# A change to a kernel

A Trainium2 kernel in raw Bass for eight cores. Each change is traced through the code before it is run; then its result is given, and at the end why.

## The inputs

From the reference program:

~~~python
kernel_name = 'mk_adaln_d1_jaxref_r4_36fe0e'
_drawn_inputs = setup_inputs
def setup_inputs(seed: int=0):
    np.random.seed(seed)
    _w = jnp.asarray
    def _L0_attn_setup():
        import jax, jax.numpy as jnp
        import numpy as np
        B, S, H_DIM = (2, 512, 512)
        N_HEADS, D_HEAD = (16, 128)
        key = jax.random.key(seed)
        k1, k2, k3 = jax.random.split(key, 3)
        x = jax.random.normal(k1, (B, S, H_DIM), dtype=jnp.float32)
        w_qkv = jax.random.normal(k2, (H_DIM, 3 * N_HEADS * D_HEAD), dtype=jnp.float32) * 0.02
        w_o = jax.random.normal(k3, (N_HEADS * D_HEAD, H_DIM), dtype=jnp.float32) * 0.02
        return {'x': x, 'w_qkv': w_qkv, 'w_o': w_o}
    _L0_attn_in = _L0_attn_setup()
    def _L0_ffn_setup():
        import jax, jax.numpy as jnp
        import numpy as np
        DIM = 512
        HID = 1408
        ZERO_POINT = 128.0
        def _qlinear(x, wq, scale):
            W = (wq.astype(jnp.float32) - ZERO_POINT) * scale[:, None]
            return jnp.einsum('bsd,hd->bsh', x, W)
        key = jax.random.key(seed)
        ks = jax.random.split(key, 7)
        B, S = (4, 512)
        sg = jax.random.uniform(ks[1], (HID,)) * (0.02 / np.sqrt(DIM)) + 0.0001
        su = jax.random.uniform(ks[3], (HID,)) * (0.02 / np.sqrt(DIM)) + 0.0001
        sd = jax.random.uniform(ks[5], (DIM,)) * (0.02 / np.sqrt(HID)) + 0.0001
        return {'x': jax.random.normal(ks[0], (B, S, DIM), dtype=jnp.float32), 'wq_gate': jax.random.randint(ks[2], (HID, DIM), 0, 64, dtype=jnp.int32), 's_gate': sg, 'wq_up': jax.random.randint(ks[4], (HID, DIM), 0, 64, dtype=jnp.int32), 's_up': su, 'wq_down': jax.random.randint(ks[6], (DIM, HID), 0, 64, dtype=jnp.int32), 's_down': sd}
    _L0_ffn_in = _L0_ffn_setup()
    _L0_c = _w((lambda *s: np.random.randn(*s).astype(np.float32) * 0.05)(8, 512))
    _L0_wmod = _w((lambda *s: np.random.randn(*s).astype(np.float32) * 0.05)(512, 6 * 512) * 512 ** (-0.5))
    _d = {'L0_attn_x': _L0_attn_in['x'], 'L0_attn_w_qkv': _L0_attn_in['w_qkv'], 'L0_attn_w_o': _L0_attn_in['w_o'], 'L0_ffn_wq_gate': _L0_ffn_in['wq_gate'], 'L0_ffn_s_gate': _L0_ffn_in['s_gate'], 'L0_ffn_wq_up': _L0_ffn_in['wq_up'], 'L0_ffn_s_up': _L0_ffn_in['s_up'], 'L0_ffn_wq_down': _L0_ffn_in['wq_down'], 'L0_ffn_s_down': _L0_ffn_in['s_down'], 'L0_c': _L0_c, 'L0_wmod': _L0_wmod}
    _x0 = _d['L0_attn_x']
    _d['L0_attn_x'] = jax.random.normal(jax.random.fold_in(jax.random.key(seed), 1), (8, 512, 512), dtype=_x0.dtype)
    del _x0
    return _d
def setup_inputs(seed=0):
    import zlib
    import numpy as np
    out = dict(_drawn_inputs(seed))
    spreads = {}
    factors = {'L0_ffn_s_gate': 8.0, 'L0_ffn_s_up': 8.0, 'L0_ffn_s_down': 8.0}
    for name, (base, spread) in spreads.items():
        noise = np.random.default_rng([zlib.crc32(name.encode()), seed]).standard_normal(out[name].shape)
        drawn = base * np.exp(spread * noise) if base else spread * noise
        out[name] = jnp.asarray(drawn.astype(out[name].dtype))
    for name, factor in factors.items():
        out[name] = (out[name] * factor).astype(out[name].dtype)
    return out
~~~

## The kernel

This version passes the check below. Parts that the changes do not touch are left out, as marked.

~~~python
import concourse.bass as bass
from concourse import mybir
from contextlib import ExitStack
B, S, D = 8, 512, 512
HEADS, DH = 16, 128
HID = 1408
P = 128
KT = D // P
ST = S // P
HT = HID // P
HALF = S // 2
GROUP = 4
SLOTS = 2 * GROUP
LAST = HEADS - 1
RAW = 4
SPARE = 2
WO_RAW = 3
ZERO_POINT = 128.0
EPS = 1e-5
NARROW = 2.0 ** 24
SCALE = float(DH) ** -0.5
RSQRT_SEED = float(0x5F1FFFF9)
RSQRT_A, RSQRT_B = 0.703952253, 2.38924456
HALLEY = 0.375 * RSQRT_A
WARM_UP = 44
SPREAD = 96
HI, LO = 0, 1
SHIFT, SCALE1 = 0, 1
DVE_COLS = (1, 2, 3)
ROW_GA, ROW_SB, ROW_CB, ROW_GB = range(4)
GATE_A, GATE_B = 0, 1
BANK_K, BANK_QV, BANK_E, BANK_SUM = 4, 5, 6, 7
BANK_WIDE = 4
BANK_PART = 4
AHEAD = 4
PIECES = [(t, slice(0, D)) for t in range(ST - 1)] + [(ST - 1, slice(0, D // 2)), (ST - 1, slice(D // 2, D))]
POOL_ADDS, DVE_ADDS = (0, 3), (1, 2, 4)
SP_STORES, ACT_STORES = (0, 2, 4), (1, 3)
WO_IN_UNIT = {2: [0, 1], 3: [2, 3], **{u: [u] for u in range(4, LAST - 1)}, LAST - 1: [LAST - 1, LAST]}
PART_UNIT = {ROW_GA: -1, ROW_SB: 5, ROW_CB: 7, ROW_GB: 9}
PART_OF = {u: r for r, u in PART_UNIT.items()}
PROJECTED = LAST - 1 - GROUP
FOLD_FROM = 1
F = P // 2
FIRST_CHECK = 4
FIRST_LOAD = 2
CHECKED = [HT - 1 - c for c in range(HT)]
def adaln_block(nc, x, wqkv, wo, wffn, scale_gate, scale_up, scale_down, c, wmod_cols, wmod_rows, out):
    f32, f32r, i32 = mybir.dt.float32, mybir.dt.float32r, mybir.dt.int32
    ALU, ACT, AX = mybir.AluOpType, mybir.ActivationFunctionType, mybir.AxisListType
    ctx = ExitStack()
    with ctx:
        def sb(name, shape, dt):
            return ctx.enter_context(nc.sbuf_tensor(name, shape, dt))
        def sem(name):
            return ctx.enter_context(nc.semaphore(name))
        def as_f32(ap):
            return ap.bitcast(f32)
# ... lines 59 to 76 left out
        gates = sb("gates", [P, 2, D], f32)
        sd_row = sb("sd_row", [P, D], f32)
        ident = sb("ident", [P, P], f32)
        ones_r = sb("ones_r", [P, P], f32r)
        ones = sb("ones", [P, 1], f32)
        neg_zero = sb("neg_zero", [P, 1], f32)
        shift_scale0 = sb("shift_scale0", [P, 2], f32)
        cT = sb("cT", [P, KT], f32)
        cS = sb("cS", [P, KT], f32)
        mod1 = sb("mod1", [P, KT, 2], f32)
        mod2 = sb("mod2", [P, 2, KT], f32)
        sg_col = sb("sg_col", [P, HT], f32)
        su_col = sb("su_col", [P, HT], f32)
        neg_max = sb("neg_max", [P, ST], f32)
        row_sum = sb("row_sum", [P, ST], f32)
        inv_sum = sb("inv_sum", [P, ST], f32)
        squares = sb("squares", [P, HT], f32)
        square_max = sb("square_max", [P, 1], f32)
        wide = sb("wide", [P, 1], f32)
# ... lines 96 to 107 left out
        part, gate_sign = silu[:, 0, :], silu[:, 1, :]
# ... lines 109 to 113 left out
        row_in = [staged[:, 2 * KT * D:3 * KT * D].rearrange("p (j n) -> p j n", j=KT), hF, hF, hF]
        ps = [ctx.enter_context(nc.psum_tensor(f"bank{i}", [P, 512], f32)) for i in range(8)]
# ... lines 116 to 118 left out
        d_cols = [sem(f"d_cols{k}") for k in range(KT)]
        d_row = [sem(f"d_row{r}") for r in range(4)]
        d_wqk = [sem(f"d_wqk{i}") for i in range(2)]
        d_wv = [sem(f"d_wv{i}") for i in range(2)]
        d_w0 = [sem(f"d_w0_{a}") for a in "qkv"]
        d_wo = [sem(f"d_wo{i}") for i in range(WO_RAW)]
        d_int = [sem(f"d_int{i}") for i in range(RAW)]
        d_spare = [sem(f"d_spare{i}") for i in range(SPARE)]
        d_out = [sem(f"d_out{n}") for n in range(len(PIECES))]
        s_const, s_ones, s_cs = sem("s_const"), sem("s_ones"), sem("s_cs")
        s_colpart, s_cols, s_mod1 = sem("s_colpart"), sem("s_cols"), sem("s_mod1")
        s_part, s_parthi, s_partlo, s_row, s_guard, s_rowdone = (sem("s_part"), sem("s_parthi"), sem("s_partlo"),
                                                                 sem("s_row"), sem("s_guard"), sem("s_rowdone"))
        s_chain, s_xn, s_shift, s_xn_act = sem("s_chain"), sem("s_xn"), sem("s_shift"), sem("s_xn_act")
        s_xT, s_hF, s_hhi = sem("s_xT"), sem("s_hF"), sem("s_hhi")
        s_hlo_dve, s_hlo_pool = sem("s_hlo_dve"), sem("s_hlo_pool")
        s_wqkhi, s_wqklo, s_wvhi, s_wvlo = sem("s_wqkhi"), sem("s_wqklo"), sem("s_wvhi"), sem("s_wvlo")
        s_w0hi = sem("s_w0hi")
        s_wogate, s_wohi, s_wolo = sem("s_wogate"), sem("s_wohi"), sem("s_wolo")
# ... lines 138 to 153 left out
        DVE_LO = [(0, 1, 2, 3), (0, 3), (0, 2, 3)]
        POOL_LO = [[k for k in range(KT) if k not in ks] for ks in DVE_LO]
        def item(which, k):
            return KT * which + k
        def int_loads(tile):
            return sum(1 for t in CHECKED if t % RAW == tile % RAW)
        def ffn_raw(t):
            slot = t if t < RAW + SPARE else t - RAW - SPARE
            return raw[:, slot, :] if slot < RAW else spare[:, slot - RAW, :]
        def wait_ffn_raw(engine, t):
            if t < RAW:
                engine.wait_ge(d_int[t], 16 * int_loads(t))
            elif t < RAW + SPARE:
                engine.wait_ge(d_spare[t - RAW], 16)
            elif t < 2 * RAW + SPARE:
                engine.wait_ge(d_int[t - RAW - SPARE], 16 * (int_loads(t - RAW - SPARE) + 1))
            else:
                engine.wait_ge(d_spare[t - 2 * RAW - SPARE], 32)
        def store(engine, n):
            t, cols = PIECES[n]
            if n in POOL_ADDS:
                engine.wait_ge(s_fin_pool, POOL_ADDS.index(n) + 1)
            else:
                engine.wait_ge(s_fin_dve, DVE_ADDS.index(n) + 1)
            engine.dma_start(out_v[t, :, cols], res[:, t, cols]).then_inc(d_out[n], 16)
        def e_done(group):
            return ST * (group + 1)
        def ffn_weights(t, part_, p):
            if t % AHEAD < 2:
                return w_hl[:, t % AHEAD, p, part_ * D:(part_ + 1) * D]
            if t % AHEAD == 2:
                return (q_hl, k_hl, sum_hl)[part_][:, p, :]
            return wo_hl[:, part_, p, :]
        def probs(u, j):
            return prob[:, j, :] if u == LAST and j < 2 else ps[j][:, :]
        def folds(u):
            return FOLD_FROM <= u < LAST
        def bank_cols(k):
            return 6 + k % 2
        def bank_v(h):
            return BANK_QV if h else BANK_E
        def gate_bank(t):
            return 2 * (t - 2) if t in (2, 3) else 4 + t % 2
        def up_bank(t):
            return 2 * (t - 2) + 1 if t in (2, 3) else 6 + t % 2
        def banks_before(t):
            return t - 4 if t < 6 else t - 2
        def transposed(half, k):
            if half == 0:
                return ps[k // 2][:, k % 2 * HALF:(k % 2 + 1) * HALF]
            return ps[4 + k][:, HALF:S]
        @block.sync
        def _(sp):
            def load_w0(a):
                sp.dma_start(wqkv_raw[:, 0, a, :, :], wqkv[0, :, a, :, :]).then_inc(d_w0[a], 16)
            def load_wqk(h):
                if h >= 2:
                    sp.wait_ge(s_wqklo, 2 * (h - 1))
                sp.dma_start(wqkv_raw[:, h % 2, 0:2, :, :], wqkv[h, :, 0:2, :, :]).then_inc(d_wqk[h % 2], 16)
            def load_wv(h):
                if h >= 2:
                    sp.wait_ge(s_wvlo, h - 1)
                sp.dma_start(wqkv_raw[:, h % 2, 2, :, :], wqkv[h, :, 2, :, :]).then_inc(d_wv[h % 2], 16)
            def load_wo(h):
                sp.dma_start(wo_raw[:, h % WO_RAW, :], wo[h * DH:(h + 1) * DH, :]).then_inc(d_wo[h % WO_RAW], 16)
            def load_int(tile):
                sp.dma_start(raw[:, tile % RAW, :], wffn[tile, :, :]).then_inc(d_int[tile % RAW], 16)
            def load_row(r):
                sp.dma_start(row_in[r][:, :, :], wmod_rows[r, :, :, :]).then_inc(d_row[r], 16)
            for t in range(ST):
                sp.dma_start(res[:, t, :], x_v[t, :, :]).then_inc(d_x[t], 16)
            for k in range(KT):
                sp.dma_start(cols_in[:, k, :, :, :], wmod_cols[k, :, :, :, :]).then_inc(d_cols[k], 16)
                if k == 2:
                    load_w0(0)
            load_w0(1)
            load_w0(2)
            load_row(ROW_GA)
            load_wqk(1)
            load_wv(1)
            load_wqk(2)
            load_wv(2)
            load_wqk(3)
            for h in range(WO_RAW):
                load_wo(h)
            load_row(ROW_SB)
            sp.dma_start(sg_col[:, :], scale_gate).then_inc(d_scale, 16)
            sp.dma_start(su_col[:, :], scale_up).then_inc(d_scale, 16)
            sp.dma_start(sd_row[:, :], scale_down.partition_broadcast(P)).then_inc(d_scale, 16)
            for u in range(HEADS):
                if u + 4 < HEADS:
                    load_wqk(u + 4)
                if u + 3 < HEADS:
                    load_wv(u + 3)
                if u in PART_OF and ROW_SB <= PART_OF[u] < ROW_GB:
                    sp.wait_ge(s_part, KT * (PART_OF[u] + 1))
                    load_row(PART_OF[u] + 1)
                for h in WO_IN_UNIT.get(u, []):
                    if h + WO_RAW < HEADS:
                        sp.wait_ge(s_wolo, h + 1)
                        load_wo(h + WO_RAW)
                n = u - FIRST_LOAD
                if n == 0:
                    sp.wait_ge(s_cols, KT)
                    sp.wait_ge(s_part, KT)
                if RAW <= n < HT:
                    sp.wait_ge(s_square, n - RAW + 1)
                if 0 <= n < HT:
                    load_int(CHECKED[n])
            sp.wait_ge(s_wqklo, 2 * HEADS)
            sp.wait_ge(s_wvlo, HEADS)
            for t in range(RAW, RAW + SPARE):
                sp.dma_start(ffn_raw(t), wffn[t, :, :]).then_inc(d_spare[t - RAW], 16)
            for t in range(RAW + SPARE, HT):
                before = t - RAW - SPARE
                sp.wait_ge(s_guhi, 2 * (before + 1))
                sp.wait_ge(s_dhi, before + 1)
                sp.wait_ge(s_gulo, 2 * (before + 1))
                sp.wait_ge(s_dlo, before + 1)
                if before < RAW:
                    sp.dma_start(ffn_raw(t), wffn[t, :, :]).then_inc(d_int[before], 16)
                else:
                    sp.dma_start(ffn_raw(t), wffn[t, :, :]).then_inc(d_spare[before - RAW], 16)
            for n in SP_STORES:
                store(sp, n)
            for n in range(len(PIECES)):
                sp.wait_ge(d_out[n], 16)
        @block.gpsimd
        def _(pool):
            pool.memset(ones[:, :], 1.0).then_inc(s_const, 1)
            pool.memset(neg_zero[:, :], -ZERO_POINT).then_inc(s_const, 1)
            pool.memset(shift_scale0[:, SHIFT:SHIFT + 1], 0.0).then_inc(s_const, 1)
            pool.memset(shift_scale0[:, SCALE1:SCALE1 + 1], 1.0).then_inc(s_const, 1)
            pool.memset(ident[:, :], 0.0).then_inc(s_const, 1)
            pool.wait_ge(s_const, 5)
            pool.affine_select(out=ident[:, :], in_=ident[:, :], compare_op=ALU.not_equal, fill=1.0, base=0,
                               pattern=[[-1, P]], channel_multiplier=1).then_inc(s_const, 1)
            def split_part(h, a):
                cols = slice(a * D, (a + 1) * D)
                return pool.tensor_tensor(w_hl[:, h % 2, LO, cols],
                                          wqkv_raw[:, h % 2, a, :, :].rearrange("p k n -> p (k n)"),
                                          as_f32(w_hl[:, h % 2, HI, cols]), ALU.subtract)
            def split_wqk(h, parts=(0, 1)):
                for a in parts:
                    pool.wait_ge(s_wqkhi, 2 * h - 1)
                    split_part(h, a).then_inc(s_wqklo, 1)
            def split_wv(h):
                pool.wait_ge(s_wvhi, h + 1)
                split_part(h, 2).then_inc(s_wvlo, 1)
            def gate_wo(h):
                pool.wait_ge(s_rowdone, 1)
                pool.wait_ge(d_wo[h % WO_RAW], 16 * (h // WO_RAW + 1))
                pool.tensor_tensor(wo_raw[:, h % WO_RAW, :], wo_raw[:, h % WO_RAW, :], gates[:, GATE_A, :], ALU.mult).then_inc(s_wogate, 1)
            def split_wo(h):
                pool.wait_ge(s_wohi, h + 1)
                pool.tensor_tensor(wo_hl[:, h % SLOTS, LO, :], wo_raw[:, h % WO_RAW, :], as_f32(wo_hl[:, h % SLOTS, HI, :]),
                                   ALU.subtract).then_inc(s_wolo, 1)
            def v_lo(u):
                pool.wait_ge(s_vhi, u + 1)
                pool.tensor_tensor(v_hl[:, u % SLOTS, LO, :], v_sum[:, :], as_f32(v_hl[:, u % SLOTS, HI, :]),
                                   ALU.subtract).then_inc(s_vlo, 1)
            def split_h(which, cols):
                for k in POOL_LO[which]:
                    pool.wait_ge(s_hhi, item(which, k) + 1)
                    pool.tensor_tensor(hT_hl[:, LO, k, cols], hF[:, k, cols], as_f32(hT_hl[:, HI, k, cols]),
                                       ALU.subtract).then_inc(s_hlo_pool, 1)
            for a in range(2):
                pool.wait_ge(d_w0[a], 16)
                pool.tensor_copy(w_hl[:, 0, HI, a * D:(a + 1) * D],
                                 wqkv_raw[:, 0, a, :, :].rearrange("p k n -> p (k n)")).then_inc(s_w0hi, 1)
                pool.wait_ge(s_w0hi, a + 1)
                split_part(0, a).then_inc(s_wqklo, 1)
            split_wv(0)
            split_wqk(1)
            for u in range(LAST):
# ... lines 329 to 337 left out
                if not folds(u):
                    pool.wait_ge(s_sumhi, u + 1)
                    pool.tensor_tensor(sum_hl[:, LO, :], prob_sum[:, :], as_f32(sum_hl[:, HI, :]), ALU.subtract).then_inc(s_sumlo, 1)
                for h in heads:
                    split_wo(h)
# ... lines 343 to 345 left out
            for n in POOL_ADDS:
                t, cols = PIECES[n]
                pool.wait_ge(s_gated, n + 1)
                pool.tensor_tensor(res[:, t, cols], res[:, t, cols], down[:, t, cols], ALU.add).then_inc(s_fin_pool, 1)
        @block.scalar
        def _(act):
            act.dma_start(cT[:, :], c).then_inc(d_c, 16)
            act.preload_act_table(ACT.Silu)
            act.wait_ge(d_c, 16)
            act.activation(cS[:, :], cT[:, :], ACT.Silu).then_inc(s_cs, 1)
            act.preload_act_table(ACT.Exp)
            act.wait_ge(s_const, 6)
            act.activation(ones_r[:, :], ident[:, :], ACT.Copy, scale=0.0, bias=1.0).then_inc(s_ones, 1)
            def wv_hi0():
                act.wait_ge(d_w0[2], 16)
                act.activation(w_hl[:, 0, HI, 2 * D:3 * D], wqkv_raw[:, 0, 2, :, :].rearrange("p k n -> p (k n)"),
                               ACT.Copy).then_inc(s_wvhi, 1)
            def wqk_hi(h):
                act.wait_ge(d_wqk[h % 2], 16 * ((h + 1) // 2))
                if h >= 2:
                    act.wait_ge(s_k, h - 1)
                act.activation(w_hl[:, h % 2, HI, 0:2 * D],
                               wqkv_raw[:, h % 2, 0:2, :, :].rearrange("p a k n -> p (a k n)"), ACT.Copy).then_inc(s_wqkhi, 2)
            def wv_hi(h):
                act.wait_ge(d_wv[h % 2], 16 * ((h + 1) // 2))
                if h >= 2:
                    act.wait_ge(s_v, h - 1)
                act.activation(w_hl[:, h % 2, HI, 2 * D:3 * D],
                               wqkv_raw[:, h % 2, 2, :, :].rearrange("p k n -> p (k n)"), ACT.Copy).then_inc(s_wvhi, 1)
            def wo_hi(h):
                act.wait_ge(s_wogate, h + 1)
                if h >= SLOTS:
                    act.wait_ge(s_e, e_done(h // GROUP - 2))
                act.activation(wo_hl[:, h % SLOTS, HI, :], wo_raw[:, h % WO_RAW, :], ACT.Copy).then_inc(s_wohi, 1)
            def q_hi(h):
                act.wait_ge(s_q, h + 1)
                act.activation(q_hl[:, HI, :], ps[BANK_QV][:, :], ACT.Copy, scale=SCALE).then_inc(s_qhi, 1)
            def k_hi(h):
                act.wait_ge(s_k, h + 1)
                act.activation(k_hl[:, HI, :], ps[BANK_K][:, :], ACT.Copy).then_inc(s_khi, 1)
            def exps(u):
                if u:
                    act.wait_ge(s_psum, u)
                if u == LAST:
                    act.wait_ge(s_fold, LAST - FOLD_FROM)
                for j in range(ST):
                    act.wait_ge(s_max, ST * u + j + 1)
                    act.activation(probs(u, j), ps[j][:, :], ACT.Exp, bias=neg_max[:, j:j + 1],
                                   accum_out=row_sum[:, j:j + 1]).then_inc(s_prob, 1)
            def upper_half(u):
                act.wait_ge(s_psum, u + 1)
                if u > FOLD_FROM:
                    act.wait_ge(s_fold, u - FOLD_FROM)
                act.activation(upper, ps[ST - 1][F:P, :], ACT.Copy).then_inc(s_upper, 1)
            def sum_hi(u):
                if u:
                    act.wait_ge(s_sum, u)
                if folds(u):
                    act.wait_ge(s_fold, u - FOLD_FROM + 1)
                    act.activation(sum_hl[0:F, HI, :], ps[ST - 1][0:F, :], ACT.Copy).then_inc(s_sumhi, 1)
                else:
                    act.wait_ge(s_psum, u + 1)
                    act.activation(sum_hl[:, HI, :], prob_sum[:, :], ACT.Copy).then_inc(s_sumhi, 1)
            def v_copy(u):
                act.wait_ge(s_v, u + 1)
                if u:
                    act.wait_ge(s_vsum, u)
                act.activation(v_raw[:, :], ps[bank_v(u)][:, :], ACT.Copy).then_inc(s_vraw, 1)
            def v_hi(u):
                act.wait_ge(s_vsum, u + 1)
                if u >= SLOTS:
                    act.wait_ge(s_e, e_done(u // GROUP - 2))
                act.activation(v_hl[:, u % SLOTS, HI, :], v_sum[:, :], ACT.Copy).then_inc(s_vhi, 1)
            def part_hi(n):
                act.wait_ge(s_part, KT * ((ROW_GA, ROW_GB)[n] + 1))
                act.activation(part_hl[:, HI, :], part, ACT.Copy).then_inc(s_parthi, 1)
            def square(n):
                tile = CHECKED[n]
                loads = sum(1 for t in CHECKED[:n + 1] if t % RAW == tile % RAW)
                act.wait_ge(d_int[tile % RAW], 16 * loads)
                keep = tile < RAW
                if keep:
                    act.wait_ge(s_part, 4 * KT)
                act.activation(squared if keep else as_f32(raw[:, tile % RAW, :]), raw[:, tile % RAW, :], ACT.Square,
                               bias=neg_zero[:, :], accum_out=squares[:, n:n + 1]).then_inc(s_square, 1)
            def modulate(k, cols, in_, shift, scale):
                act.activation(hF[:, k, cols], in_, ACT.Identity, scale=scale, bias=shift).then_inc(s_hF, 1)
            def modulate_half(half):
                cols = slice(half * HALF, (half + 1) * HALF)
                for k in range(KT):
                    act.wait_ge(s_xT, KT + 2 * half + k // 2 + 1)
                    modulate(k, cols, transposed(half, k), mod2[:, SHIFT, k:k + 1], mod2[:, SCALE1, k:k + 1])
# ... lines 438 to 454 left out
            def down_weights(t):
                if t >= AHEAD:
                    act.wait_ge(s_down, t - AHEAD + 1)
                elif t == 2:
                    act.wait_ge(s_sum, HEADS)
                act.activation(ffn_weights(t, 2, HI), ffn_raw(t)[:, 2 * D:3 * D], ACT.Copy,
                               bias=-ZERO_POINT).then_inc(s_dhi, 1)
# ... lines 462 to 530 left out
        def _(dve):
            chain = [0]
            def steps_done():
                dve.wait_ge(s_chain, chain[0])
            def count(ins):
                ins.then_inc(s_chain, 1)
                chain[0] += 1
            def link(ins):
                count(ins)
                steps_done()
            def ln_stats(t):
                count(dve.bn_stats(bn[:, t, :], res[:, t, :]))
# ... lines 543 to 558 left out
            def normalise(t):
                dve.tensor_scalar(xn[:, t, :], res[:, t, :], mv[:, t, 0:1], rstd[:, t:t + 1],
                                  ALU.subtract, ALU.mult).then_inc(s_xn, 1)
            def h_hi(which, cols, k):
                dve.wait_ge(s_hF, item(which, k) + 1)
                dve.tensor_copy(hT_hl[:, HI, k, cols], hF[:, k, cols]).then_inc(s_hhi, 1)
            def h_lo(which, cols, k):
                dve.wait_ge(s_hhi, item(which, k) + 1)
                dve.tensor_tensor(hT_hl[:, LO, k, cols], hF[:, k, cols], as_f32(hT_hl[:, HI, k, cols]),
                                  ALU.subtract).then_inc(s_hlo_dve, 1)
            def split_h(which, cols):
                for pair in ((0, 1), (2, 3)):
                    for k in pair:
                        h_hi(which, cols, k)
                    for k in pair:
                        if k in DVE_LO[which]:
                            h_lo(which, cols, k)
            def maxima(u):
                for j in range(ST):
                    dve.wait_ge(s_score, ST * u + j + 1)
                    dve.tensor_reduce(neg_max[:, j:j + 1], ps[j][:, :], AX.X, ALU.max, negate=True).then_inc(s_max, 1)
            def sum_probs(u, between=None):
                dve.wait_ge(s_prob, ST * u + ST)
                dve.reciprocal(inv_sum[:, :], row_sum[:, :]).then_inc(s_inv, 1)
# ... lines 583 to 596 left out
            def sum_last():
# ... lines 598 to 600 left out
                dve.wait_ge(s_inv, ST * LAST + 1)
                dve.tensor_scalar(ps[2][:, :], ps[2][:, :], inv_sum[:, 2:3], None, ALU.mult).then_inc(s_inv, 1)
                dve.wait_ge(s_inv, ST * LAST + 2)
                dve.scalar_tensor_tensor(prob_sum[:, :], prob[:, 0, :], inv_sum[:, 0:1], ps[2][:, :],
                                         ALU.mult, ALU.add).then_inc(s_inv, 1)
                dve.wait_ge(s_inv, ST * LAST + 3)
                dve.scalar_tensor_tensor(ps[3][:, :], ps[3][:, :], inv_sum[:, 3:4], prob_sum[:, :],
                                         ALU.mult, ALU.add).then_inc(s_inv, 1)
                dve.wait_ge(s_inv, ST * LAST + 4)
                dve.scalar_tensor_tensor(prob_sum[:, :], prob[:, 1, :], inv_sum[:, 1:2], ps[3][:, :],
                                         ALU.mult, ALU.add).then_inc(s_psum, 1)
            def fold(u):
                dve.wait_ge(s_upper, u - FOLD_FROM + 1)
                dve.tensor_tensor(ps[ST - 1][0:F, :], ps[ST - 1][0:F, :], upper, ALU.add).then_inc(s_fold, 1)
            def sum_lo(u):
                dve.wait_ge(s_sumhi, u + 1)
                dve.tensor_tensor(sum_hl[F:P, HI, :], ps[ST - 1][0:F, :], as_f32(sum_hl[0:F, HI, :]),
                                  ALU.subtract).then_inc(s_sumlo, 1)
            def q_lo(h):
                dve.wait_ge(s_qhi, h + 1)
                dve.scalar_tensor_tensor(q_hl[:, LO, :], ps[BANK_QV][:, :], SCALE, as_f32(q_hl[:, HI, :]),
                                         ALU.mult, ALU.subtract).then_inc(s_qlo, 1)
            def k_lo(h):
                dve.wait_ge(s_khi, h + 1)
                dve.tensor_tensor(k_hl[:, LO, :], ps[BANK_K][:, :], as_f32(k_hl[:, HI, :]), ALU.subtract).then_inc(s_klo, 1)
            def scale_v(u):
                dve.wait_ge(s_vraw, u + 1)
                dve.wait_ge(s_sum, u + 1)
                if u:
                    dve.wait_ge(s_vlo, u)
                dve.tensor_tensor(v_sum[:, :], v_raw[:, :], ps[BANK_SUM][:, :], ALU.mult).then_inc(s_vsum, 1)
            def accumulate(n, t, bank):
                dve.wait_ge(s_e, n + 1)
                dve.tensor_tensor(res[:, t, :], ps[bank][:, :], res[:, t, :], ALU.add).then_inc(s_acc, 1)
            def row_part(r, blocks=range(KT)):
                dve.wait_ge(d_row[r], 16)
                if r:
                    dve.wait_ge(s_row, r)
                total = part if r else ps[BANK_SUM][:, :]
                if 0 in blocks:
                    dve.tensor_scalar(total, row_in[r][:, 0, :], cS[:, 0:1], None, ALU.mult).then_inc(s_part, 1)
                for j in blocks:
                    if j == 0:
                        continue
                    dve.wait_ge(s_part, KT * r + j)
                    dve.scalar_tensor_tensor(total if j < KT - 1 else part, row_in[r][:, j, :], cS[:, j:j + 1], total,
                                             ALU.mult, ALU.add).then_inc(s_part, 1)
            def part_lo(n):
                dve.wait_ge(s_parthi, n + 1)
                dve.tensor_tensor(part_hl[:, LO, :], part, as_f32(part_hl[:, HI, :]), ALU.subtract).then_inc(s_partlo, 1)
            def row_finish(r):
                dve.wait_ge(s_row, r + 1)
                if r in (ROW_SB, ROW_CB):
                    kind = SHIFT if r == ROW_SB else SCALE1
                    dve.tensor_scalar(mod2[:, kind, :], ps[BANK_SUM][:, 0:KT], float(kind == SCALE1), None, ALU.add).then_inc(s_rowdone, 1)
                    return
                n = (ROW_GA, ROW_GB).index(r)
                gate = gates[:, n, :]
                steps = 4 * n
                dve.tensor_scalar(gate_sign, ps[BANK_SUM][:, :], 0.0, 0.5, ALU.is_ge, ALU.subtract).then_inc(s_guard, 1)
                dve.wait_ge(s_guard, steps + 1)
                dve.scalar_tensor_tensor(gate, ps[BANK_SUM][:, :], 4.0, gate_sign, ALU.mult, ALU.mult).then_inc(s_guard, 1)
                dve.wait_ge(s_guard, steps + 2)
                if r == ROW_GB:
                    gate_end(n).then_inc(s_guard, 1)
                    dve.wait_ge(s_guard, steps + 3)
                    dve.wait_ge(d_scale, 48)
                    dve.tensor_tensor(gate, gate, sd_row[:, :], ALU.mult).then_inc(s_rowdone, 1)
            def gate_end(n):
                gate = gates[:, n, :]
                return dve.scalar_tensor_tensor(gate, gate, 0.5, gate_sign, ALU.max, ALU.mult)
            def gate_a_end():
                dve.wait_ge(s_guard, 2)
                gate_end(GATE_A).then_inc(s_rowdone, 1)
                dve.sem_inc(s_guard, 2)
            def col_part(k, between=None):
                n = DVE_COLS.index(k)
                dve.wait_ge(d_cols[k], 16)
                dve.wait_ge(s_cs, 1)
                total = ps[BANK_PART][:, n * P:(n + 1) * P]
                cols = lambda j: cols_in[:, k, j, SCALE1, :]
                dve.tensor_scalar(total, cols(0), cS[:, 0:1], None, ALU.mult).then_inc(s_colpart, 1)
                if between:
                    between()
                for j in range(1, KT):
                    dve.wait_ge(s_colpart, KT * n + j)
                    dve.scalar_tensor_tensor(total if j < KT - 1 else cols_part[k], cols(j), cS[:, j:j + 1], total,
                                             ALU.mult, ALU.add).then_inc(s_colpart, 1)
            def mod1_cols(k):
                dve.wait_ge(s_cols, k + 1)
                dve.tensor_tensor(mod1[:, k, :], ps[bank_cols(k)][:, 0:2 * SPREAD:SPREAD], shift_scale0[:, :],
                                  ALU.add).then_inc(s_mod1, 1)
            def h_lo_first(k):
                dve.wait_ge(s_hhi, k + 1)
                dve.tensor_tensor(hT_hl[:, LO, k, :], ps[k][:, :], as_f32(hT_hl[:, HI, k, :]), ALU.subtract).then_inc(s_hlo_dve, 1)
            dve.wait_ge(s_const, 4)
            for t in range(ST):
                dve.wait_ge(d_x[t], 16)
                ln_stats(t)
            ln_rstd(range(ST))
            normalise(0)
            dve.scalar_tensor_tensor(xn_shift[:, :], mv[:, ST - 1, 0:1], -1.0, rstd[:, ST - 1:ST], ALU.mult, ALU.mult).then_inc(s_shift, 1)
            for t in range(1, ST - 1):
                normalise(t)
            mod1_cols(0)
# ... lines 706 to 718 left out
            for u in range(HEADS):
# ... lines 720 to 729 left out
                    k_lo(u + 1)
                else:
                    sum_last()
                if folds(u):
                    fold(u)
                if u + 1 in PART_OF and u >= 0:
                    row_part(PART_OF[u + 1], range(KT // 2))
                if folds(u):
                    sum_lo(u)
                if ends is not None:
                    row_finish(ends)
                if u == 1:
                    gate_a_end()
                if starts is not None:
                    row_part(starts, range(KT // 2, KT))
            dve.wait_ge(s_psum, HEADS)
            dve.wait_ge(s_sum, LAST)
            dve.tensor_copy(sum_hl[:, HI, :], prob_sum[:, :]).then_inc(s_sumhi, 1)
            dve.wait_ge(s_sumhi, HEADS)
# ... lines 749 to 751 left out
            dve.wait_ge(s_wide, 1)
            dve.tensor_scalar(wide[:, :], square_max[:, :], NARROW, None, ALU.is_ge).then_inc(s_wide, 1)
            scale_v(LAST)
            dve.wait_ge(s_vsum, HEADS)
# ... lines 756 to 759 left out
            def accumulate_last(t):
                accumulate(PROJECTED + t, t, t)
                dve.wait_ge(s_acc, PROJECTED + t + 1)
                ln_stats(t)
# ... lines 764 to 777 left out
            def gate_up_lo(t):
                dve.wait_ge(s_guhi, 2 * (t + 1))
                for a in range(2):
                    lo_part(t, a).then_inc(s_gulo, 1)
            def down_lo(t):
                dve.wait_ge(s_dhi, t + 1)
                lo_part(t, 2).then_inc(s_dlo, 1)
            def lo_part(t, a):
                return dve.scalar_tensor_tensor(ffn_weights(t, a, LO), ffn_raw(t)[:, a * D:(a + 1) * D], -ZERO_POINT,
                                                as_f32(ffn_weights(t, a, HI)), ALU.add, ALU.subtract)
# ... lines 788 to 817 left out
            def gated(n, t, cols):
                dve.wait_ge(s_total, t + 1)
                into = down[:, t, cols] if n in POOL_ADDS else ps[t][:, cols]
                dve.tensor_tensor(into, ps[t][:, cols], gates[:, GATE_B, cols], ALU.mult).then_inc(s_gated, 1)
            def add(n, t, cols):
                dve.wait_ge(s_gated, n + 1)
                dve.tensor_tensor(res[:, t, cols], ps[t][:, cols], res[:, t, cols], ALU.add).then_inc(s_fin_dve, 1)
# ... lines 825 to 832 left out
        def _(pe):
            ALL_PASSES = ((LO, HI), (HI, LO), (HI, HI))
            def product(out_, lhsT_hl, rhs_hl, start, stop, passes=ALL_PASSES):
                for n, (left, right) in enumerate(passes):
                    ins = pe.matmul(out_, lhsT_hl(left), rhs_hl(right), start=start and n == 0,
                                    stop=stop and n == len(passes) - 1)
                return ins
            def wait_h(which, k):
                for ks, s_hlo in ((DVE_LO, s_hlo_dve), (POOL_LO, s_hlo_pool)):
                    if k in ks[which]:
                        pe.wait_ge(s_hlo, sum(len(before) for before in ks[:which]) + ks[which].index(k) + 1)
            def products_of_h(out_, weights, which, cols, steps, start, stop):
                for n, (k, (left, right)) in enumerate(steps):
# ... lines 846 to 852 left out
            def project_first_q(his, los, start, stop):
                steps = [(k, (w, HI)) for k in his for w in (HI, LO)] + [(k, (HI, LO)) for k in los]
                return products_of_h(ps[BANK_QV][:, :], lambda p, k: w_hl[:, 0, p, k * DH:(k + 1) * DH], 0, slice(0, S),
                                     steps, start, stop)
            def project(a, h, bank, blocks=range(KT)):
                for k in blocks:
                    o = a * D + k * DH
                    last = product(ps[bank][:, :], lambda p: w_hl[:, h % 2, p, o:o + DH],
                                   lambda p: hT_hl[:, p, k, :], k == 0, k == KT - 1)
                if blocks[-1] == KT - 1:
                    last.then_inc((s_q, s_k, s_v)[a], 1)
            def project_q(h, blocks=range(KT)):
                pe.wait_ge(s_wqklo, 2 * h + 1)
                if h <= 2:
                    pe.wait_ge(s_qlo, h)
                else:
                    pe.wait_ge(s_vraw, h - 1)
                project(0, h, BANK_QV, blocks)
            def project_k(h, blocks=range(KT)):
                pe.wait_ge(s_wqklo, 2 * h + 2)
                project(1, h, BANK_K, blocks)
            def project_v(h, blocks=range(KT)):
                pe.wait_ge(s_wvlo, h + 1)
                if 0 < h < LAST:
                    pe.wait_ge(s_qlo, h + 2)
                elif h == LAST:
                    pe.wait_ge(s_vraw, h)
                project(2, h, bank_v(h), blocks)
            def scores(u):
                pe.wait_ge(s_qlo, u + 1)
                pe.wait_ge(s_klo, u + 1)
                if u:
                    pe.wait_ge(s_psum, u)
                for j in range(ST):
                    if folds(u - 1) and j == ST - 1:
                        pe.wait_ge(s_sumlo, u)
                    product(ps[j][:, :], lambda p: q_hl[:, p, j * P:(j + 1) * P], lambda p: k_hl[:, p, :],
                            True, True).then_inc(s_score, 1)
            def query_sums(u):
                pe.wait_ge(s_sumlo, u + 1)
                if u - 1 in PART_OF:
                    if PART_OF[u - 1] == ROW_GA:
                        pe.wait_ge(s_guard, 2)
                    else:
                        pe.wait_ge(s_rowdone, PART_OF[u - 1] + 1)
                elif u:
                    pe.wait_ge(s_vsum, u)
                if folds(u):
                    ins = pe.matmul(ps[BANK_SUM][:, :], ones_r[:, :], sum_hl[:, HI, :], start=True, stop=True)
                else:
                    for p in (LO, HI):
                        ins = pe.matmul(ps[BANK_SUM][:, :], ones_r[:, :], sum_hl[:, p, :], start=p == LO, stop=p == HI)
                ins.then_inc(s_sum, 1)
            def project_out(bank, t, heads, start, stop):
                for h in heads:
                    ins = product(ps[bank][:, :], lambda p: v_hl[:, h % SLOTS, p, t * P:(t + 1) * P],
                                  lambda p: wo_hl[:, h % SLOTS, p, :], start and h == heads[0], stop and h == heads[-1])
                return ins
            def project_group(u):
                group, t = u // GROUP - 1, u % ST
                heads = range(GROUP * group, GROUP * (group + 1))
                pe.wait_ge(s_vlo, heads[-1] + 1)
                pe.wait_ge(s_wolo, heads[-1] + 1)
                if u > GROUP:
                    pe.wait_ge(s_acc, u - GROUP)
                project_out(BANK_E, t, heads, True, True).then_inc(s_e, 1)
            def modulation_row(u, r):
                if u:
                    pe.wait_ge(s_vsum, u)
                if r in (ROW_GA, ROW_GB):
                    pe.wait_ge(s_partlo, (ROW_GA, ROW_GB).index(r) + 1)
                    for p in (LO, HI):
                        ins = pe.matmul(ps[BANK_SUM][:, :], ones_r[:, :], part_hl[:, p, :], start=p == LO, stop=p == HI)
                else:
                    pe.wait_ge(s_part, KT * (r + 1))
                    for k in range(KT):
                        ins = pe.matmul(ps[BANK_SUM][:, k:k + 1], part[:, k * P:(k + 1) * P], ones[:, :], start=True, stop=True)
                ins.then_inc(s_row, 1)
            def warm(count):
                for i in range(count):
                    pe.transpose(ps[7][:, i % 4 * P:(i % 4 + 1) * P], ident[:, :], ident[:, :])
            def modulation_col(k, a):
                column = ps[bank_cols(k)][:, a * SPREAD:(a + 1) * SPREAD]
                if k >= 2 and a == SHIFT:
                    pe.wait_ge(s_mod1, k - 1)
                if k in DVE_COLS and a == SCALE1:
                    pe.wait_ge(s_colpart, KT * (DVE_COLS.index(k) + 1))
                    ins = pe.matmul(column, cols_part[k], ones[:, :].broadcast_to([P, SPREAD]), start=True, stop=True)
                else:
# ... lines 942 to 947 left out
            def transpose_tile(t):
                half, o = t // 2, t % 2 * P
                pe.wait_ge(s_xn, ST + t)
                for k in range(KT):
                    ins = pe.transpose(transposed(half, k)[:, o:o + P], xn[:, t, k * P:(k + 1) * P], ident[:, :])
                    if t % 2 and k % 2:
                        ins.then_inc(s_xT, 1)
            def gate_up(t, cols, passes, which=None, done=True, between=None):
                for half, (bank, sem_done, sem_read) in enumerate(((gate_bank(t), s_gate, s_silu), (up_bank(t), s_up, s_hid))):
                    if t >= AHEAD:
# ... lines 958 to 970 left out
            def project_down(t, tiles, passes):
                for j in tiles:
                    ins = product(ps[j][:, :], lambda p: hid_hl[:, t % 4, p, j * P:(j + 1) * P],
                                  lambda p: ffn_weights(t, 2, p), t == 0, t == HT - 1, passes)
                return ins
            def ffn(narrow):
# ... lines 977 to 979 left out
                def wait_down(t):
                    pe.wait_ge(s_hidlo, t + 1)
                    pe.wait_ge(d_ready, t + 1)
                def transpose_second():
                    for t in (2, 3):
                        transpose_tile(t)
# ... lines 986 to 1010 left out
                for j in range(ST):
# ... lines 1012 to 1015 left out
                    project_down(last, (j,), down_passes).then_inc(s_total, 1)
            pe.wait_ge(s_const, 6)
            with pe.Fori(0, WARM_UP // 4):
                warm(4)
            pe.wait_ge(s_cs, 1)
            modulation_col(0, SHIFT)
            modulation_col(0, SCALE1)
# ... lines 1023 to 1048 left out
            project_k(0, [2])
            project_first_q([3], [3], False, True).then_inc(s_q, 1)
            project_k(0, [3])
            pe.wait_ge(s_ones, 1)
            project_v(0, range(KT - 1))
            for u in range(LAST):
                scores(u)
                if u:
                    query_sums(u - 1)
                project_q(u + 1, range(1, KT) if u == 1 else range(KT))
                project_k(u + 1)
                if u == 0:
                    project_v(0, [KT - 1])
                    project_q(2, [0])
                if u - 1 in PART_OF:
                    modulation_row(u, PART_OF[u - 1])
                if u:
                    project_v(u)
                if GROUP <= u < LAST - 1:
                    project_group(u)
            scores(LAST)
            query_sums(LAST - 1)
            project_v(LAST)
            before = range(HEADS - 2 * GROUP, HEADS - GROUP)
# ... lines 1073 to 1085 left out
            pe.wait_ge(s_wide, 2)
            pe.matmul(ps[BANK_WIDE][0:1, 0:1], wide[:, :], ones[:, :], start=True, stop=True).then_inc(s_widemm, 1)
            pe.wait_ge(s_vlo, HEADS)
            pe.wait_ge(s_wolo, HEADS)
            for t in (0, 1):
                project_out(t, t, [LAST], False, True).then_inc(s_e, 1)
            project_out(2, 2, [*early, LAST - 1, LAST], False, True).then_inc(s_e, 1)
            project_out(3, 3, before, True, False).then_inc(s_before, 1)
            for t in (0, 1):
                transpose_tile(t)
            project_out(3, 3, [*early, LAST - 1, LAST], False, True).then_inc(s_e, 1)
            pe.wait_ge(s_wide_count, 1)
            wide_weights = pe.value_load(wide_count[0:1, 0:1], min_val=0, max_val=P)
# ... lines 1099 to 1102 left out
def kernel(**inputs):
# ... lines 1104 to 1126 left out
    t = {name: nc.dram_tensor(name, v.shape, _mybir.dt.from_np(v.dtype), kind="ExternalInput").ap() for name, v in maps[0].items()}
    out = nc.dram_tensor("out", (S, D), _mybir.dt.float32, kind="ExternalOutput").ap()
# ... lines 1129 to 1133 left out
~~~

## The check

Each version is built for the chip and then run in the instruction-level simulator with its race detector on. The run must end, and the outputs must be finite and agree with the reference within bounds. A version can fail by a data race, a semaphore race, a deadlock, NaN or inf, wrong values, a read of memory that it has not written, or a refusal by the build. The simulator fills memory that was never written with NaN and refuses most reads of bytes that still belong to an earlier tile.

## Change 1, to the kernel above

~~~diff
--- before.py
+++ after.py
@@ -22,12 +22,13 @@
 RSQRT_SEED = float(0x5F1FFFF9)
 RSQRT_A, RSQRT_B = 0.703952253, 2.38924456
 HALLEY = 0.375 * RSQRT_A
-WARM_UP = 44
+WARM_UP = 48
 SPREAD = 96
 HI, LO = 0, 1
 SHIFT, SCALE1 = 0, 1
 DVE_COLS = (1, 2, 3)
-ROW_GA, ROW_SB, ROW_CB, ROW_GB = range(4)
+ROW_GA, PAIR_0, PAIR_1, ROW_GB = range(4)
+MOD_GA, MOD_SB, MOD_CB, MOD_GB = range(4)
 GATE_A, GATE_B = 0, 1
 BANK_K, BANK_QV, BANK_E, BANK_SUM = 4, 5, 6, 7
 BANK_WIDE = 4
@@ -37,8 +38,9 @@
 POOL_ADDS, DVE_ADDS = (0, 3), (1, 2, 4)
 SP_STORES, ACT_STORES = (0, 2, 4), (1, 3)
 WO_IN_UNIT = {2: [0, 1], 3: [2, 3], **{u: [u] for u in range(4, LAST - 1)}, LAST - 1: [LAST - 1, LAST]}
-PART_UNIT = {ROW_GA: -1, ROW_SB: 5, ROW_CB: 7, ROW_GB: 9}
+PART_UNIT = {ROW_GA: -1, PAIR_0: 5, PAIR_1: 7, ROW_GB: 9}
 PART_OF = {u: r for r, u in PART_UNIT.items()}
+ROWS_DONE = (ROW_GA, PAIR_1, ROW_GB)
 PROJECTED = LAST - 1 - GROUP
 FOLD_FROM = 1
 F = P // 2
@@ -83,6 +85,8 @@
         shift_scale0 = sb("shift_scale0", [P, 2], f32)
         cT = sb("cT", [P, KT], f32)
         cS = sb("cS", [P, KT], f32)
+        c_pair = sb("c_pair", [P, 2, KT], f32)
+        halves = sb("halves", [P, 2], f32)
         mod1 = sb("mod1", [P, KT, 2], f32)
         mod2 = sb("mod2", [P, 2, KT], f32)
         sg_col = sb("sg_col", [P, HT], f32)
@@ -125,7 +129,8 @@
         d_int = [sem(f"d_int{i}") for i in range(RAW)]
         d_spare = [sem(f"d_spare{i}") for i in range(SPARE)]
         d_out = [sem(f"d_out{n}") for n in range(len(PIECES))]
-        s_const, s_ones, s_cs = sem("s_const"), sem("s_ones"), sem("s_cs")
+        s_const, s_ones, s_cs, s_cpair, s_halves = (sem("s_const"), sem("s_ones"), sem("s_cs"), sem("s_cpair"),
+                                                    sem("s_halves"))
         s_colpart, s_cols, s_mod1 = sem("s_colpart"), sem("s_cols"), sem("s_mod1")
         s_part, s_parthi, s_partlo, s_row, s_guard, s_rowdone = (sem("s_part"), sem("s_parthi"), sem("s_partlo"),
                                                                  sem("s_row"), sem("s_guard"), sem("s_rowdone"))
@@ -219,7 +224,12 @@
             def load_int(tile):
                 sp.dma_start(raw[:, tile % RAW, :], wffn[tile, :, :]).then_inc(d_int[tile % RAW], 16)
             def load_row(r):
-                sp.dma_start(row_in[r][:, :, :], wmod_rows[r, :, :, :]).then_inc(d_row[r], 16)
+                if r not in (PAIR_0, PAIR_1):
+                    sp.dma_start(row_in[r][:, :, :], wmod_rows[(MOD_GA, MOD_GB)[r > PAIR_1], :, :, :]).then_inc(d_row[r], 16)
+                    return
+                from_ = slice((r - PAIR_0) * F, (r - PAIR_0 + 1) * F)
+                sp.dma_start(row_in[r][0:F, :, :], wmod_rows[MOD_SB, from_, :, :]).then_inc(d_row[r], 16)
+                sp.dma_start(row_in[r][F:P, :, :], wmod_rows[MOD_CB, from_, :, :]).then_inc(d_row[r], 16)
             for t in range(ST):
                 sp.dma_start(res[:, t, :], x_v[t, :, :]).then_inc(d_x[t], 16)
             for k in range(KT):
@@ -236,7 +246,7 @@
             load_wqk(3)
             for h in range(WO_RAW):
                 load_wo(h)
-            load_row(ROW_SB)
+            load_row(PAIR_0)
             sp.dma_start(sg_col[:, :], scale_gate).then_inc(d_scale, 16)
             sp.dma_start(su_col[:, :], scale_up).then_inc(d_scale, 16)
             sp.dma_start(sd_row[:, :], scale_down.partition_broadcast(P)).then_inc(d_scale, 16)
@@ -245,7 +255,7 @@
                     load_wqk(u + 4)
                 if u + 3 < HEADS:
                     load_wv(u + 3)
-                if u in PART_OF and ROW_SB <= PART_OF[u] < ROW_GB:
+                if u in PART_OF and PAIR_0 <= PART_OF[u] < ROW_GB:
                     sp.wait_ge(s_part, KT * (PART_OF[u] + 1))
                     load_row(PART_OF[u] + 1)
                 for h in WO_IN_UNIT.get(u, []):
@@ -354,6 +364,10 @@
             act.wait_ge(d_c, 16)
             act.activation(cS[:, :], cT[:, :], ACT.Silu).then_inc(s_cs, 1)
             act.preload_act_table(ACT.Exp)
+            act.wait_ge(s_cs, 1)
+            for n in range(2):
+                for into in (slice(0, F), slice(F, P)):
+                    act.activation(c_pair[into, n, :], cS[n * F:(n + 1) * F, :], ACT.Copy).then_inc(s_cpair, 1)
             act.wait_ge(s_const, 6)
             act.activation(ones_r[:, :], ident[:, :], ACT.Copy, scale=0.0, bias=1.0).then_inc(s_ones, 1)
             def wv_hi0():
@@ -633,26 +647,30 @@
                 dve.wait_ge(s_e, n + 1)
                 dve.tensor_tensor(res[:, t, :], ps[bank][:, :], res[:, t, :], ALU.add).then_inc(s_acc, 1)
             def row_part(r, blocks=range(KT)):
-                dve.wait_ge(d_row[r], 16)
-                if r:
-                    dve.wait_ge(s_row, r)
+                pair = r in (PAIR_0, PAIR_1)
+                by = (lambda j: c_pair[:, r - PAIR_0, j:j + 1]) if pair else (lambda j: cS[:, j:j + 1])
+                dve.wait_ge(d_row[r], 32 if pair else 16)
+                if pair:
+                    dve.wait_ge(s_cpair, 4)
+                if r in (PAIR_0, ROW_GB):
+                    dve.wait_ge(s_row, 1 if pair else 2)
                 total = part if r else ps[BANK_SUM][:, :]
-                if 0 in blocks:
-                    dve.tensor_scalar(total, row_in[r][:, 0, :], cS[:, 0:1], None, ALU.mult).then_inc(s_part, 1)
                 for j in blocks:
-                    if j == 0:
+                    if j == 0 and r != PAIR_1:
+                        dve.tensor_scalar(total, row_in[r][:, 0, :], by(0), None, ALU.mult).then_inc(s_part, 1)
                         continue
                     dve.wait_ge(s_part, KT * r + j)
-                    dve.scalar_tensor_tensor(total if j < KT - 1 else part, row_in[r][:, j, :], cS[:, j:j + 1], total,
+                    dve.scalar_tensor_tensor(total if j < KT - 1 else part, row_in[r][:, j, :], by(j), total,
                                              ALU.mult, ALU.add).then_inc(s_part, 1)
             def part_lo(n):
                 dve.wait_ge(s_parthi, n + 1)
                 dve.tensor_tensor(part_hl[:, LO, :], part, as_f32(part_hl[:, HI, :]), ALU.subtract).then_inc(s_partlo, 1)
             def row_finish(r):
-                dve.wait_ge(s_row, r + 1)
-                if r in (ROW_SB, ROW_CB):
-                    kind = SHIFT if r == ROW_SB else SCALE1
-                    dve.tensor_scalar(mod2[:, kind, :], ps[BANK_SUM][:, 0:KT], float(kind == SCALE1), None, ALU.add).then_inc(s_rowdone, 1)
+                dve.wait_ge(s_row, ROWS_DONE.index(r) + 1)
+                if r == PAIR_1:
+                    dve.tensor_tensor(mod2[:, :, :].rearrange("p a k -> p k a"),
+                                      ps[BANK_SUM][:, 0:2 * KT].rearrange("p (k a) -> p k a", k=KT),
+                                      shift_scale0[:, :].unsqueeze(1).broadcast_to([P, KT, 2]), ALU.add).then_inc(s_rowdone, 1)
                     return
                 n = (ROW_GA, ROW_GB).index(r)
                 gate = gates[:, n, :]
@@ -693,6 +711,9 @@
             def h_lo_first(k):
                 dve.wait_ge(s_hhi, k + 1)
                 dve.tensor_tensor(hT_hl[:, LO, k, :], ps[k][:, :], as_f32(hT_hl[:, HI, k, :]), ALU.subtract).then_inc(s_hlo_dve, 1)
+            for n in range(2):
+                for kind in range(2):
+                    dve.memset(halves[n * F:(n + 1) * F, kind:kind + 1], float(n == kind)).then_inc(s_halves, 1)
             dve.wait_ge(s_const, 4)
             for t in range(ST):
                 dve.wait_ge(d_x[t], 16)
@@ -736,7 +757,7 @@
                     row_part(PART_OF[u + 1], range(KT // 2))
                 if folds(u):
                     sum_lo(u)
-                if ends is not None:
+                if ends in ROWS_DONE:
                     row_finish(ends)
                 if u == 1:
                     gate_a_end()
@@ -890,11 +911,11 @@
                             True, True).then_inc(s_score, 1)
             def query_sums(u):
                 pe.wait_ge(s_sumlo, u + 1)
-                if u - 1 in PART_OF:
+                if PART_OF.get(u - 1) in ROWS_DONE:
                     if PART_OF[u - 1] == ROW_GA:
                         pe.wait_ge(s_guard, 2)
                     else:
-                        pe.wait_ge(s_rowdone, PART_OF[u - 1] + 1)
+                        pe.wait_ge(s_rowdone, ROWS_DONE.index(PART_OF[u - 1]) + 1)
                 elif u:
                     pe.wait_ge(s_vsum, u)
                 if folds(u):
@@ -925,8 +946,9 @@
                         ins = pe.matmul(ps[BANK_SUM][:, :], ones_r[:, :], part_hl[:, p, :], start=p == LO, stop=p == HI)
                 else:
                     pe.wait_ge(s_part, KT * (r + 1))
+                    pe.wait_ge(s_halves, 4)
                     for k in range(KT):
-                        ins = pe.matmul(ps[BANK_SUM][:, k:k + 1], part[:, k * P:(k + 1) * P], ones[:, :], start=True, stop=True)
+                        ins = pe.matmul(ps[BANK_SUM][:, 2 * k:2 * k + 2], part[:, k * P:(k + 1) * P], halves[:, :], start=True, stop=True)
                 ins.then_inc(s_row, 1)
             def warm(count):
                 for i in range(count):
@@ -1060,7 +1082,7 @@
                 if u == 0:
                     project_v(0, [KT - 1])
                     project_q(2, [0])
-                if u - 1 in PART_OF:
+                if PART_OF.get(u - 1) in ROWS_DONE:
                     modulation_row(u, PART_OF[u - 1])
                 if u:
                     project_v(u)
~~~

### Trace

1. The hunks, in order.
- WARM_UP goes from 44 to 48. Row ids become GA, PAIR_0, PAIR_1, GB, and MOD_* index DRAM. PART_UNIT is renamed and ROWS_DONE=(0,2,3) is new.
- New SBUF: `c_pair` [P,2,4], `halves` [P,2]. New semaphores: `s_cpair`, `s_halves`.
- `load_row` issues two 64-partition DMAs for a pair into `hF`, on one `d_row[r]`. Two SP lines are renamed.
- ACT adds four copies from `cS` to `c_pair`.
- `row_part` gets a new scalar, new waits and a changed j==0 rule. `row_finish` writes `mod2` in one instruction.
- DVE adds four memsets of `halves`; the call of `row_finish` is gated.
- On PE, the waits of `query_sums`, the matmuls of `modulation_row` and its call site change.

2. WARM_UP. `pe.Fori(0, WARM_UP // 4)` makes 12 trips instead of 11, and each writes bank 7. DVE's first use of bank 7 for GA comes after `mod1_cols(0)`, which waits on `s_cols`; PE raises that after the warm-up. Closed.

3. Does `load_row` fetch the right DRAM rows? For r=0, `(MOD_GA, MOD_GB)[r > PAIR_1]` gives 0, and for r=3 it gives 3. PAIR_0 takes partitions 0..63 of MOD_SB into 0..63 and of MOD_CB into 64..127. PAIR_1 does the same with 64..127. The MOD numbers equal the old row numbers, so the DRAM layout needs no change.

4. Two DMAs share `d_row[r]`. The Trainium skill's DMA page warns that an intermediate count does not say which bytes have landed. The wait is `32 if pair else 16`, the full total, and no other DMA uses that semaphore. Closed by that line.

5. Is `hF` overwritten too early? SP at u=5 waits `s_part >= 4*(1+1) = 8` before loading PAIR_1, so all four PAIR_0 reads have finished. At u=7 it waits for 12 before loading GB. PAIR_0 goes into `hF` at the place of the old SB load. No read of a block is left open.

6. `c_pair`. ACT waits `s_cs` 1 for its own Silu, then copies `cS[n*F:(n+1)*F, :]` to both halves for n=0,1: four increments. Input and output both start at 0 or 64, with 64 partitions each. A shift between partition halves already occurs in `sum_lo`, from 0:F to F:P, on DVE; for ACT the skill states no rule on it, but both are whole quadrants and the engine's operands carry separate start addresses. Every byte of `c_pair` is covered (2 halves x 2 n x 4 columns). The reader waits `s_cpair` 4. Copy is a filler in every table set per the ScalarE page, so Exp being active does no harm.

7. The arithmetic of the pair. On partition p<64 PAIR_0 multiplies SB row p by `cS[p]`, and on 64+p it multiplies CB row p by `cS[p]`. PAIR_1 adds rows 64+p times `cS[64+p]`. So `part` holds the SB sums below and the CB sums above.
Trips: PAIR_0 j=0 writes `part` by `tensor_scalar` (s_part 5), and j=1..3 wait 5, 6, 7 and raise 6, 7, 8. PAIR_1 j=0 does not enter the `r != PAIR_1` branch; it waits 4*2+0 = 8 and adds onto `part`, so the read-after-write is guarded. Its j=3 raises 12. GB starts anew and ends at 16, so the waits of 4 and 16 in `part_hi`, and `square`'s 4*KT, keep their meaning.

8. The removed `s_row` wait for PAIR_1: can `part` be overwritten under a reader? Between the pair halves PE reads nothing, since `modulation_row` skips PAIR_0. PAIR_0 itself waits `s_row` 1, raised by GA's matmuls, which waited `s_partlo`, hence after both reads of the GA partial. GB waits `s_row` 2, raised after the PAIR_1 matmuls that read `part`. Both overwrites are ordered.

9. Counts of `s_row` and `s_rowdone`. Calls of `modulation_row`: u=0 for GA, u=8 for PAIR_1, u=10 for GB, raising 1, 2, 3. `PART_OF.get(u - 1)` gives None elsewhere, which is not in ROWS_DONE, and id 0 is handled by membership, not truth. `row_finish` waits 1, 2, 3 through `ROWS_DONE.index(r) + 1`. `s_rowdone` then reaches 1, 2, 3. Printed waits: `gate_wo` on 1, `query_sums(8)` on 2, `query_sums(10)` on 3. No printed wait asks for 4. Could a left-out line ask for 4? Those lines are not shown and cannot be checked.

10. Bank 7. At u=7 PE runs `query_sums(6)`: u-1=5 is PAIR_0, so it takes the `elif` and waits `s_vsum` 6, which is `scale_v(5)`, the last reader. At u=8, after `query_sums(7)`, `modulation_row(8, PAIR_1)` waits `s_vsum` 8, so `scale_v(7)` has read the bank. It writes columns 0..7; DVE reads them after `s_row` 2, and `query_sums(8)` waits `s_rowdone` 2. No pair of engines meets in the bank unordered.

11. The matmuls: `part[:, k*P:(k+1)*P]` is stationary [128,128], `halves` is moving [128,2], the output is [128,2] fp32 at byte 8k. Each `start=True` clears bits and not data, by the PSUM page, and nothing accumulates, so earlier columns survive. Column 2k sums the lower partitions, 2k+1 the upper ones.
`halves`: n=0 writes 1,0 into 0:64, n=1 writes 0,1 into 64:128; four increments and PE waits 4. All bytes written.

12. The `mod2` write. Output `p a k -> p k a` is [P,4,2] with element (k,a) at a*4+k; input is columns 2k+a; the addend is `shift_scale0`, 0 for shift and 1 for scale, broadcast over k. All three shapes are [P,4,2]. One input lies in PSUM and one in SBUF, within the one-PSUM-input rule, and steps in later dims stay in the row. `shift_scale0` was covered by `dve.wait_ge(s_const, 4)`.

13. Do ACT's `mod2` reads stay ordered without an SB `s_rowdone`? `query_sums(8)` waits `s_rowdone` 2 on PE; later PE transposes raise `s_xT`, and `modulate_half` waits for that. `gates` for GB likewise pass through `query_sums(10)` and `s_total`.

14. Deadlock. DVE in unit 8 waits `s_row` 2 for GB's first half. PE in unit 8 needs `s_part` 12 (DVE unit 7) and `s_vsum` 8, earlier than that wait. The wait stands where the old wait on CB's row stood. PAIR_1's first half in unit 6 needs the load issued after `s_part` 8 in unit 5. The definitions of `starts` and `ends` are left out. No cycle in the printed lines.

15. Space grows by 40 bytes of payload per partition, plus padding; the total cannot be formed.

16. Weighing. No fault is found. The riskiest new access is PAIR_1's accumulation onto `part` without an `s_row` wait, closed by `dve.wait_ge(s_part, KT * r + j)` at 8 and by GB's wait on `s_row` 2. What remains open is left-out waits on `s_rowdone` and left-out uses of the old names. The forecast is a pass.

Verdict before the run: it passes the check (chance of passing: 88 in 100).

### Result

The version passed the check. It also gave the right result on a Trainium2 chip.

## Why change 1 passed

A near version failed with a data race:

~~~text
RaceCondition: Serialization hazard (Pool instruction with Q7 core 4 writing SBUF partitions 64-79 then Pool instruction with Q7 core 0 writing SBUF partitions 64-79): the earlier instruction is Pool instruction #11 and engine Pool is only synchronized with Pool instructions through #9 when the current instruction issues; two Q7 cores both reading, or both writing, the same 16 SBUF partitions at the same time can corrupt data and hang the Pool engine (seen on trn2 hardware). Make the Pool engine wait for the earlier instruction's completion before it issues the current one.
Earlier instruction:
[cut]
~~~

From that version to this one:

~~~diff
--- before.py
+++ after.py
@@ -299,7 +299,4 @@
             pool.affine_select(out=ident[:, :], in_=ident[:, :], compare_op=ALU.not_equal, fill=1.0, base=0,
                                pattern=[[-1, P]], channel_multiplier=1).then_inc(s_const, 1)
-            for n in range(2):
-                for kind in range(2):
-                    pool.memset(halves[n * F:(n + 1) * F, kind:kind + 1], float(n == kind)).then_inc(s_halves, 1)
             def split_part(h, a):
                 cols = slice(a * D, (a + 1) * D)
@@ -715,4 +712,7 @@
                 dve.wait_ge(s_hhi, k + 1)
                 dve.tensor_tensor(hT_hl[:, LO, k, :], ps[k][:, :], as_f32(hT_hl[:, HI, k, :]), ALU.subtract).then_inc(s_hlo_dve, 1)
+            for n in range(2):
+                for kind in range(2):
+                    dve.memset(halves[n * F:(n + 1) * F, kind:kind + 1], float(n == kind)).then_inc(s_halves, 1)
             dve.wait_ge(s_const, 4)
             for t in range(ST):
~~~

The place where this could most easily have broken is who fills `halves`. Its four pieces start at partition 0 for n=0 and at 64 for n=1. In this version DVE writes them, with `dve.memset(halves[n * F:(n + 1) * F, kind:kind + 1], float(n == kind)).then_inc(s_halves, 1)`, and PE reads them after `pe.wait_ge(s_halves, 4)`.

The near version had the same memsets on Pool, straight after `affine_select`. On Pool the cores are counted from the operand's start partition. A full-height instruction has core 4 on 64–79; a memset that starts at 64 has core 0 there. The message names exactly that pair of cores on 64–79, with no wait between them. The earlier instruction is cut from the message, but by elimination it is `affine_select`: the five memsets before it are covered by `pool.wait_ge(s_const, 5)` and the n=0 memsets reach only cores 0–3. The rule that decides is the message's: Pool must wait for the earlier instruction before another core writes the same 16 partitions.

On DVE there are no Q7 cores, and every printed Pool operand starts at partition 0. The accumulation over the pair is sound too: PAIR_1's j=0 waits for `s_part` 8, and `modulation_row` waits for 12. The chip gave the right result as well.

The trace in hindsight. One sentence of step 9 is false: `PART_OF.get(u - 1)` does not give None for every other unit, since at u=6 it gives PAIR_0, as step 10 itself uses for `query_sums(6)`. PAIR_0 is not in ROWS_DONE either, so the calls and counts of step 9 stand. Steps 7 to 10 decide the ordering: `s_part` runs 5 to 8 for PAIR_0, 9 to 12 for PAIR_1 and 13 to 16 for GB, and `s_row` and `s_rowdone` reach 3. Step 11 counted the four memsets and PE's wait but did not ask why they sit on DVE, which is the point the near version's run exposes; step 16's choice of riskiest access misses it.

Step 2 rested partly on left-out lines: the raise of `s_cols` and the place of GA's `row_part`. Step 14 rested on the unseen `starts` and `ends`. The pass settles, for the simulator, the doubts about left-out waits on `s_rowdone` and left-out uses of the old names, and the partition-shifting ACT copies; the chip's right result supports the copies there.

To carry over. When a change fills a buffer in pieces that start at different partitions, check which engine does it: on Pool the cores count from each operand's start, so a piece starting at 64 needs a wait after a full-height Pool instruction that may still be running.
